# A change to a kernel

A Trainium2 kernel in raw Bass. Each change is traced through the code before it is run; then its result is given, and at the end why.

## The inputs

From the reference program:

~~~python
kernel_name = 'mk_conv_preact_d4_conv_nchw2048_r2_3e54d6'
~~~

The reference program's inputs, by name, type and shape:

~~~text
x: float32 [4, 1024, 32, 32]
L0_conv_cfc_w: float32 [1024, 3]
L0_conv_bn_w: float32 [1024]
L0_conv_bn_b: float32 [1024]
L1_conv_cfc_w: float32 [1024, 3]
L1_conv_bn_w: float32 [1024]
L1_conv_bn_b: float32 [1024]
L2_conv_cfc_w: float32 [1024, 3]
L2_conv_bn_w: float32 [1024]
L2_conv_bn_b: float32 [1024]
L3_conv_conv_w: float32 [1024, 1024, 1, 9]
L3_conv_conv_b: float32 [1024]
L3_conv_prelu_a: float32 []
~~~

## The kernel

This version passes the check below. Parts that the changes do not touch are left out, as marked.

~~~python
import concourse.bass as bass
from concourse import mybir
from contextlib import ExitStack
import itertools
def gated_norm_and_column_scan_kernel(nc, x_cols, w_t, gate_params, conv_bias, prelu_slope, out_cols):
    fp32 = mybir.dt.float32
    fp32r = mybir.dt.float32r
    bf16 = mybir.dt.bfloat16
    i32 = mybir.dt.int32
    ALU = mybir.AluOpType
    ACT = mybir.ActivationFunctionType
    AX = mybir.AxisListType
    P, CT, COLS, NH = x_cols.shape
    N = 4
    H = NH // N
    C = CT * P
    PIX = H * COLS
    LAYERS = gate_params.shape[1]
    GROUP = C // 32
    NSTAT = 3
    MEDIAN_RANK = C * NSTAT // 2 - 1
    GN_EPS = 1e-5
    BN_DIV = 1.0 / (1.0 + 1e-5) ** 0.5
    HALF = C // 2
    STEPS = 2 * (COLS - 1)
    SEARCH_LO, SEARCH_WIDTH = -149 / 256, 2.0
    MARKS = P // N
    CELLS = [32, 32, 32, 32, 16]
    ROUNDS = len(CELLS)
    STEP = [SEARCH_WIDTH / 32 ** (k + 1) for k in range(ROUNDS - 1)]
    STEP.append(STEP[-1] / CELLS[-1])
    VALUES = NSTAT * CT
    SPREAD = VALUES * P
    ACT_SHARE = SPREAD // 2
    BIG = 1e30
    COPY_COL = COLS - 4
    WARM_UPS = 11
    ctx = ExitStack()
    with ctx:
        def sb(name, shape, dt=fp32):
            return ctx.enter_context(nc.sbuf_tensor(name, shape, dt))
        def pb(name, shape, dt=fp32):
            return ctx.enter_context(nc.psum_tensor(name, shape, dt))
        def sem(name):
            return ctx.enter_context(nc.semaphore(name))
        x_sb = sb("x_sb", [P, CT, COLS, NH])
        w_hi = sb("w_hi", [P, CT, C], fp32r)
        landing = ExitStack()
        w_raw = landing.enter_context(nc.sbuf_tensor("w_raw", [P, CT, C], fp32))
# ... lines 50 to 52 left out
        ident = sb("ident", [P, P])
        a_scale = sb("a_scale", [P, N, CT])
        a_shift = sb("a_shift", [P, N, CT])
# ... lines 56 to 62 left out
        def tmp(name, shape, dt=fp32):
            return scratch.enter_context(nc.sbuf_tensor(name, shape, dt))
        bn_parts = tmp("bn_parts", [P, CT, N, 2, 6])
        half_max = tmp("half_max", [P, 2, N, CT])
        mean_div = tmp("mean_div", [P, N, CT])
        mean_var = tmp("mean_var", [P, N, CT, 2])
        stat = tmp("stat", [P, N, NSTAT, CT])
        unit = tmp("unit", [P, N, NSTAT, CT])
        tall = tmp("tall", [P, N, NSTAT, CT])
        cube = tmp("cube", [P, N, NSTAT + 1, CT])
        below_flags = tmp("below_flags", [P, SPREAD - ACT_SHARE], mybir.dt.uint8)
        params = tmp("params", [P, LAYERS, NSTAT + 2, CT])
        group_ones = tmp("group_ones", [P, P])
        ones_bf = tmp("ones_bf", [P, P], bf16)
        ones = tmp("ones", [P, P])
# ... lines 78 to 80 left out
        thr = tmp("thr", [P, ROUNDS])
        advance = tmp("advance", [P, ROUNDS])
        base = tmp("base", [P, ROUNDS + 1])
        last_step = tmp("last_step", [P, N])
        lo_by_image = tmp("lo_by_image", [P, N])
        below = tmp("below", [P, ROUNDS])
        balance = tmp("balance", [P, ROUNDS])
        excess = tmp("excess", [P, 1])
        under = tmp("under", [P, 1], bf16)
        under_steps = tmp("under_steps", [P, 2, N], bf16)
        spread = tmp("spread", [P, 2, N, VALUES])
        tops = tmp("tops", [P, 2 * N])
        middle = tmp("middle", [2 * N, 1])
        fold = tmp("fold", [2 * N, N])
        halves = tmp("halves", [2 * N, N])
        rstd = tmp("rstd", [P, 2, N, CT])
        var = tmp("var", [P, 2, N, CT])
        t1 = tmp("t1", [P, 2, N, CT])
        t2 = tmp("t2", [P, 2, N, CT])
        gate = tmp("gate", [P, N, CT])
        grow = tmp("grow", [P, N, CT])
        pull = tmp("pull", [P, N, CT])
        scaled = tmp("scaled", [P, N, CT])
        scratch.close()
        s_hi = sb("s_hi", [P, CT, NH], fp32r)
        s_lo = sb("s_lo", [P, CT, NH], fp32r)
        act_buf = sb("act_buf", [P, HALF])
        spreading = ExitStack()
        ps_values = spreading.enter_context(nc.psum_tensor("ps_values", [P, SPREAD], fp32))
# ... lines 110 to 113 left out
        ps_turn = [ps_turns[:, r * 512:(r + 1) * 512] for r in range(2)]
        ps_below = pb("ps_below", [P, 2 * 512])
        ps_group = pb("ps_group", [P, 512])
        ps_means = ps_group[:, 0:N * CT]
        ps_cell = ps_group[:, 64:65]
        ps_floors = ps_group[:, 128:128 + 2 * N]
        ps_second = pb("ps_second", [P, 512])
        ps_var = ps_second[:, 0:N * CT]
        ps_mid = ps_second[:, 64:64 + P]
        ps_med = ps_second[:, 256:256 + N]
        ps_warm = ps_below[:, 0:512]
# ... lines 125 to 135 left out
        means_asked = sem("means_asked")
        means_given = sem("means_given")
        vars_asked = sem("vars_asked")
        vars_given = sem("vars_given")
        consts_ready = sem("consts_ready")
        unit_ready = sem("unit_ready")
        dve_copied = sem("dve_copied")
        act_copied = sem("act_copied")
        pool_copied = sem("pool_copied")
        x_back = sem("x_back")
        spread_low = sem("spread_low")
# ... lines 147 to 150 left out
        act_counted = sem("act_counted")
        below_ready = sem("below_ready")
# ... lines 153 to 157 left out
        median_ready = sem("median_ready")
# ... lines 159 to 181 left out
        block = ctx.enter_context(nc.Block())
        W_LOADS = 2 * CT
        MASKS = 4
        CONSTS = 4 + ROUNDS - 1
        def w_half(tile, h):
            return tile[:, h // 2, (h % 2) * HALF:(h % 2 + 1) * HALF]
        def over_rows(v, cts=CT):
            return v[:, :, :].rearrange("p n c -> p c n").unsqueeze(3).broadcast_to([P, cts, N, H])
        def column(w, ct0=0, cts=CT):
            return x_sb[:, ct0:ct0 + cts, bass.ds(w, 1), :].rearrange("p c w m -> p c (w m)")
        def by_image(col):
            return col.rearrange("p c (n h) -> p c n h", n=N)
        waste = [t[:, :].rearrange("p (w h) -> p w h", w=COLS) for t in (ps_prods, ps_turns)]
        def vector_images(ct):
            return 2 - ct % 2
        act_passes = 1 + sum(2 * (N - vector_images(ct)) for ct in range(CT))
        def copies(k, c0):
            col = x_sb[:, c0:c0 + 4, COPY_COL + k, :].rearrange("p c (n j) -> p c n j", n=N)
            each = unit[:, :, k, c0:c0 + 4].rearrange("p n c -> p c n").unsqueeze(3).broadcast_to([P, 4, N, MARKS])
            return col, each
        act_signs = stage[:, 0:ACT_SHARE // 2].bitcast(bf16)
        stage_col = stage[:, :].rearrange("p (c m) -> p c m", c=CT)
        spare_col = column(COLS - 1)
        @block.sync
        def _(sp):
            for ct in range(CT):
                for b in range(2):
                    cols = slice(b * COLS // 2, (b + 1) * COLS // 2)
                    sp.dma_start(x_sb[:, ct, cols, :], x_cols[:, ct, cols, :]).then_inc(x_loaded[ct][b], 16)
            for ct in range(CT):
                sp.dma_start(w_raw[:, ct, :], w_t[:, ct, :]).then_inc(w_loaded[ct], 16)
# ... lines 213 to 235 left out
        def _(pool):
# ... lines 237 to 253 left out
            pool.tensor_scalar(blocks_bf[:, :], group_ones[:, :], float(GROUP), 0.0, ALU.mult, ALU.add)\
                .then_inc(consts_ready, 1)
            image_of = group_ones[:, :].rearrange("p (n j) -> p n j", n=N)[:, :, 0]
            pool.tensor_scalar(last_step[:, :], image_of, GROUP * STEP[-1], 0.0, ALU.mult, ALU.add)\
                .then_inc(consts_ready, 1)
            pool.iota(places[:, :], [[-MARKS, N]], base=1, channel_multiplier=1,
                      allow_small_or_imprecise_dtypes=True).then_inc(masks_started, 1)
            pool.wait_ge(masks_started, 4)
            pool.tensor_tensor(places[:, :], places[:, :], image_of, ALU.mult).then_inc(masks_started, 1)
            pool.wait_ge(masks_started, 5)
            pool.tensor_tensor(places[:, 0:2], places[:, 0:2], places[:, 2:4], ALU.add).then_inc(masks_started, 1)
# ... lines 265 to 288 left out
            w_halves = iter(range(W_LOADS))
            def split_low():
                for h in itertools.islice(w_halves, 1):
                    pool.wait_ge(w_hi_done, h // 2 + 1)
                    pool.tensor_tensor(w_half(w_lo, h), w_half(w_raw, h), w_half(w_hi, h).bitcast(fp32), ALU.subtract)\
                        .then_inc(w_lo_done, 1)
            for layer in range(LAYERS):
                pool.wait_ge(unit_ready, 2 * layer + 2)
                pool.tensor_copy(*copies(2, 4)).then_inc(pool_copied, 1)
                pool.wait_ge(spread_high, layer + 1)
                if layer > 0:
                    split_low()
                split_low()
                for k in range(1, ROUNDS):
                    pool.wait_ge(thr_ready, layer * (ROUNDS - 1) + k)
                    pool.tensor_tensor(base[:, k + 1:k + 2], thr[:, k:k + 1], advance[:, k:k + 1], ALU.add)\
                        .then_inc(base_ready, 1)
                    if k == ROUNDS - 1:
                        pool.wait_ge(base_ready, (layer + 1) * (ROUNDS - 1))
                        firsts = ident[:, :].rearrange("p (n j) -> p n j", n=N)[:, :, 0]
                        pool.tensor_scalar(lo_by_image[:, :], firsts, base[:, ROUNDS:ROUNDS + 1], 0.0, ALU.mult, ALU.add)\
# ... lines 310 to 319 left out
        def _(act):
# ... lines 321 to 326 left out
            def plane_sum(n, ct, func, out, **affine):
                nonlocal passes
                if passes >= 2:
                    act.wait_ge(act_summed, passes - 1)
                act.activation(waste[passes % 2], x_sb[:, ct, :, n * H:(n + 1) * H], func,
                               accum_out=out, **affine).then_inc(act_summed, 1)
                passes += 1
# ... lines 334 to 347 left out
            def split_high(count):
                for ct in itertools.islice(w_tiles, count):
                    act.wait_ge(w_loaded[ct], 16)
                    act.activation(w_hi[:, ct, :], w_raw[:, ct, :], ACT.Copy).then_inc(w_hi_done, 1)
            def count_signs(layer, k):
                act.activation(act_signs, ps_values[:, 0:ACT_SHARE], ACT.Sign, bias=thr[:, k:k + 1], scale=-1.0,
                               accum_out=balance[:, k:k + 1]).then_inc(act_counted, 1)
            split_high(3)
            act.wait_ge(consts_ready, CONSTS)
            for layer in range(LAYERS):
                act.wait_ge(unit_ready, 2 * layer + 1)
                for c0 in (0, 4):
                    act.activation(*copies(0, c0), ACT.Copy).then_inc(act_copied, 1)
                act.wait_ge(unit_ready, 2 * layer + 2)
                act.activation(*copies(2, 0), ACT.Copy).then_inc(act_copied, 1)
                act.wait_ge(spread_low, layer + 1)
                if layer > 0:
                    act.wait_ge(act_counted, layer * ROUNDS)
                count_signs(layer, 0)
                for k in range(1, ROUNDS):
                    act.wait_ge(thr_ready, layer * (ROUNDS - 1) + k)
                    act.wait_ge(act_counted, layer * ROUNDS + k)
                    count_signs(layer, k)
                act.wait_ge(logits_ready, layer + 1)
# ... lines 372 to 397 left out
        def _(pe):
            pe.wait_ge(masks_ready, MASKS)
            pe.wait_ge(consts_ready, CONSTS)
            def keep_warm(count, bank):
                for _ in range(count):
                    pe.matmul(bank[:, :], ones_bf[:, :], ones_bf[:, :].unsqueeze(1).broadcast_to([P, 4, P]), start=True, stop=True)
            pe.wait_ge(act_summed, act_passes - 4)
            keep_warm(10, ps_warm)
            for layer in range(LAYERS + 1):
                pe.wait_ge(means_asked, layer + 1)
                pe.matmul(ps_means, group_ones[:, :], stat[:, :, 0, :], start=True, stop=True)\
                    .then_inc(means_given, 1)
                keep_warm(1, ps_warm)
                pe.wait_ge(vars_asked, layer + 1)
                pe.matmul(ps_var, group_ones[:, :], t1[:, 0, :, :].rearrange("p n c -> p (n c)"),
                          start=True, stop=True).then_inc(vars_given, 1)
                if layer == LAYERS:
                    break
                keep_warm(8, ps_warm)
                for s in range(VALUES):
                    k, c = divmod(s, CT)
                    if s == 0:
                        pe.wait_ge(act_copied, 3 * layer + 1)
                    if s == 4:
                        pe.wait_ge(act_copied, 3 * layer + 2)
                    if s == 8:
                        pe.wait_ge(dve_copied, 2 * layer + 1)
                    if s == 12:
                        pe.wait_ge(dve_copied, 2 * layer + 2)
                    if s == 16:
                        pe.wait_ge(act_copied, 3 * layer + 3)
                    if s == 20:
                        pe.wait_ge(pool_copied, layer + 1)
                    last = pe.transpose(ps_values[:, s * P:(s + 1) * P], x_sb[:, c, COPY_COL + k, :], ident[:, :])
                    if s == ACT_SHARE // P - 1:
                        last.then_inc(spread_low, 1)
                last.then_inc(spread_high, 1)
                keep_warm(3, ps_second)
                for k in range(ROUNDS - 1):
                    pe.wait_ge(under_ready, layer * (ROUNDS - 1) + k + 1)
                    pe.matmul(ps_cell, blocks_bf[:, :], under[:, :], start=True, stop=True).then_inc(cells_counted, 1)
                    if k < ROUNDS - 2:
                        keep_warm(4, ps_second)
                pe.wait_ge(lo_ready, layer + 1)
                pe.matmul(ps_floors, ones[:, :], lo_by_image[:, :].unsqueeze(1).broadcast_to([P, 2, N]),
                          start=True, stop=False)
                pe.wait_ge(below_ready, layer + 1)
                pe.matmul(ps_floors, ones_bf[:, :], under_steps[:, :, :].rearrange("p u n -> p (u n)"),
                          start=False, stop=True).then_inc(floors_ready, 1)
                pe.wait_ge(tops_ready, layer + 1)
                pe.matmul(ps_mid[0:2 * N, 0:P], tops[:, :], ident[:, :], start=True, stop=True)\
                    .then_inc(tops_turned, 1)
                pe.wait_ge(median_ready, layer + 1)
                pe.matmul(ps_med, ones[0:2 * N, :], halves[:, :], start=True, stop=True)\
                    .then_inc(median_spread, 1)
                keep_warm(4, ps_warm)
            pe.wait_ge(w_lo_done, W_LOADS)
            for _ in range(WARM_UPS):
                pe.matmul(ps_warm, w_hi[:, 0, 0:P], w_hi[:, 0, 0:HALF], start=True, stop=True)
            def unit_products(c, k, between=None):
                w_cols = slice(c * HALF, (c + 1) * HALF)
                pe.matmul(ps_prod[c], s_hi[:, k, :], w_hi[:, k, w_cols], start=(k == 0), stop=False)
                if between:
                    between()
                pe.matmul(ps_prod[c], s_hi[:, k, :], w_lo[:, k, w_cols], start=False, stop=False)
                return pe.matmul(ps_prod[c], s_lo[:, k, :], w_hi[:, k, w_cols],
                                 start=False, stop=(k == CT - 1))
            def turn(r, copies):
                pe.wait_ge(raw_copied, copies)
                for j in range(2):
                    q = 2 * r + j
                    last = pe.transpose(ps_turn[r][:, j * P:(j + 1) * P], act_buf[:, q * P:(q + 1) * P], ident[:, :])
                last.then_inc(transposed, 1)
# ... lines 471 to 500 left out
        def _(dve):
            links = [0]
            def link(ins):
                links[0] += 1
                ins.then_inc(dve_link, 1)
                dve.wait_ge(dve_link, links[0])
            def rsqrt(out, a, u, v):
                link(dve.tensor_scalar(out.bitcast(i32), a.bitcast(i32), -0.5, float(0x5F3759DF), ALU.mult, ALU.add))
                for _ in range(3):
                    link(dve.tensor_tensor(u, out, out, ALU.mult))
                    link(dve.scalar_tensor_tensor(v, u, -0.5, a, ALU.mult, ALU.mult))
                    link(dve.scalar_tensor_tensor(out, v, 1.5, out, ALU.add, ALU.mult))
            group_var, plane_var = var[:, 0, :, :], var[:, 1, :, :]
            group_rstd, plane_rstd = rstd[:, 0, :, :], rstd[:, 1, :, :]
            for ct in range(CT):
# ... lines 516 to 525 left out
                                             x_sb[:, ct, cols, :].rearrange("p w (n h) -> p n w h", n=N),
                                             AX.XY, ALU.max)
            link(last)
            dve.tensor_tensor(stat[:, :, 1, :], half_max[:, 0, :, :], half_max[:, 1, :, :], ALU.max)
            dve.wait_ge(act_summed, act_passes)
            dve.tensor_copy(stat[:, :, 0, :], mean_var[:, :, :, 0]).then_inc(means_asked, 1)
            dve.tensor_scalar(plane_var, mean_var[:, :, :, 1], PIX / (PIX - 1.0), 1e-30, ALU.mult, ALU.max)
            dve.memset(a_scale[:, :, :], 1.0)
            link(dve.memset(a_shift[:, :, :], 0.0))
            dve.wait_ge(masks_ready, MASKS)
            dve.wait_ge(consts_ready, CONSTS)
            dve.wait_ge(params_loaded, 48)
            dve.wait_ge(folded, 2 * LAYERS + 2)
            dve.tensor_tensor(fold[:, :], ident[0:2 * N, 0:N], ident[0:2 * N, N:2 * N], ALU.add)
            def group_norm(layer):
                if layer > 0:
                    dve.tensor_tensor(plane_var, stat[:, :, 2, :], stat[:, :, 2, :], ALU.mult)
                dve.wait_ge(means_given, layer + 1)
                means = ps_means.rearrange("p (n c) -> p n c", n=N)
                link(dve.tensor_tensor(unit[:, :, 0:2, :], stat[:, :, 0:2, :],
                                       means.unsqueeze(2).broadcast_to([P, N, 2, CT]), ALU.subtract))
                link(dve.tensor_tensor(t2[:, 0, :, :], unit[:, :, 0, :], unit[:, :, 0, :], ALU.mult))
                dve.scalar_tensor_tensor(t1[:, 0, :, :], plane_var, (PIX - 1.0) / PIX, t2[:, 0, :, :],
                                         ALU.mult, ALU.add).then_inc(vars_asked, 1)
                if layer > 0:
                    link(dve.tensor_tensor(pull[:, :, :], pull[:, :, :], grow[:, :, :], ALU.mult))
                    dve.tensor_tensor(a_scale[:, :, :], a_scale[:, :, :], scaled[:, :, :], ALU.add)
                    link(dve.tensor_tensor(a_shift[:, :, :], a_shift[:, :, :], pull[:, :, :], ALU.add))
                link(dve.tensor_tensor(pull[:, :, :], a_shift[:, :, :], means, ALU.subtract))
                dve.wait_ge(vars_given, layer + 1)
                link(dve.tensor_scalar(group_var.rearrange("p n c -> p (n c)"), ps_var,
                                       GN_EPS, None, ALU.add))
                if layer > 0:
                    rsqrt(group_rstd, group_var, t1[:, 0, :, :], t2[:, 0, :, :])
                else:
                    both = "p a n c -> p (a n c)"
                    rsqrt(*(t[:, :, :, :].rearrange(both) for t in (rstd, var, t1, t2)))
                    link(dve.tensor_tensor(stat[:, :, 2, :], plane_var, plane_rstd, ALU.mult))
            def median(layer):
                values = unit[:, :, :, :].rearrange("p n k c -> p n (k c)")
                dve.wait_ge(spread_high, layer + 1)
                for k in range(ROUNDS):
                    if k > 0:
                        dve.wait_ge(thr_ready, layer * (ROUNDS - 1) + k)
                    link(dve.tensor_scalar(below_flags[:, :], ps_values[:, ACT_SHARE:SPREAD], thr[:, k:k + 1],
                                           ACT_SHARE / 2 - MEDIAN_RANK - 0.25, ALU.is_lt, ALU.add,
                                           accum_out=below[:, k:k + 1]))
                    dve.wait_ge(act_counted, layer * ROUNDS + k + 1)
                    if k < ROUNDS - 1:
                        dve.scalar_tensor_tensor(under[:, :], below[:, k:k + 1], -2.0, balance[:, k:k + 1],
                                                 ALU.mult, ALU.is_ge).then_inc(under_ready, 1)
                        if k > 0:
                            dve.wait_ge(base_ready, layer * (ROUNDS - 1) + k)
                        dve.wait_ge(cells_counted, layer * (ROUNDS - 1) + k + 1)
                        dve.scalar_tensor_tensor(thr[:, k + 1:k + 2], ps_cell, STEP[k], base[:, k + 1:k + 2],
                                                 ALU.mult, ALU.add).then_inc(thr_ready, 1)
                last = ROUNDS - 1
                link(dve.scalar_tensor_tensor(excess[:, :], balance[:, last:last + 1], 0.5, below[:, last:last + 1],
                                              ALU.mult, ALU.add))
                for upper in range(2):
                    ins = dve.scalar_tensor_tensor(under_steps[:, upper, :], excess[:, :].broadcast_to([P, N]),
                                                   float(upper), last_step[:, :], ALU.is_le, ALU.mult)
                ins.then_inc(below_ready, 1)
                dve.wait_ge(floors_ready, layer + 1)
                floors = ps_floors.rearrange("p (u n) -> p u n", u=2)
                each = values.unsqueeze(1).broadcast_to([P, 2, N, VALUES])
                link(dve.tensor_tensor(spread[:, :, :, :], each,
                                       floors.unsqueeze(3).broadcast_to([P, 2, N, VALUES]), ALU.is_lt))
                link(dve.scalar_tensor_tensor(spread[:, :, :, :], spread[:, :, :, :], -BIG, each,
                                              ALU.mult, ALU.subtract))
                dve.tensor_reduce(tops[:, :].rearrange("p (u n) -> p u n", u=2), spread[:, :, :, :], AX.X, ALU.max)\
                    .then_inc(tops_ready, 1)
                dve.wait_ge(tops_turned, layer + 1)
                link(dve.tensor_reduce(middle[:, :], ps_mid[0:2 * N, 0:P], AX.X, ALU.max))
                dve.tensor_scalar(halves[:, :], fold[:, :], middle[:, 0:1], -0.5, ALU.mult, ALU.mult)\
                    .then_inc(median_ready, 1)
                dve.wait_ge(median_spread, layer + 1)
            for layer in range(LAYERS):
                dve.tensor_copy(cube[:, :, NSTAT, :],
                                params[:, layer, NSTAT + 1, :].unsqueeze(1).broadcast_to([P, N, CT]))
                group_norm(layer)
                dve.tensor_tensor(unit[:, :, 0:2, :], unit[:, :, 0:2, :],
                                  group_rstd.unsqueeze(2).broadcast_to([P, N, 2, CT]), ALU.mult).then_inc(unit_ready, 1)
                dve.tensor_tensor(unit[:, :, 2, :], stat[:, :, 2, :], group_rstd, ALU.mult).then_inc(unit_ready, 1)
                dve.wait_ge(unit_ready, 2 * layer + 1)
                for c0 in (0, 4):
                    dve.tensor_copy(*copies(1, c0)).then_inc(dve_copied, 1)
                median(layer)
                link(dve.tensor_tensor(tall[:, :, :, :].rearrange("p n k c -> p n (k c)"),
                                       unit[:, :, :, :].rearrange("p n k c -> p n (k c)"),
# ... lines 616 to 620 left out
                dve.tensor_reduce(gate[:, :, :], cube[:, :, :, :].rearrange("p n k c -> p n c k"), AX.X, ALU.add)\
                    .then_inc(logits_ready, 1)
                dve.wait_ge(gates_ready, layer + 1)
                link(dve.tensor_tensor(tall[:, :, :, :], unit[:, :, :, :],
                                       gate[:, :, :].unsqueeze(2).broadcast_to([P, N, NSTAT, CT]), ALU.mult))
                dve.tensor_tensor(stat[:, :, :, :], stat[:, :, :, :], tall[:, :, :, :], ALU.add)\
                    .then_inc(means_asked, 1)
                link(dve.tensor_tensor(grow[:, :, :], gate[:, :, :], group_rstd, ALU.mult))
                dve.tensor_tensor(scaled[:, :, :], a_scale[:, :, :], grow[:, :, :], ALU.mult)
            group_norm(LAYERS)
            dve.tensor_tensor(g_scale[:, :, :], a_scale[:, :, :], group_rstd, ALU.mult).then_inc(gates_folded, 1)
            link(dve.tensor_tensor(g_shift[:, :, :], pull[:, :, :], group_rstd, ALU.mult))
            def norm_column(w, count):
                dve.tensor_tensor(by_image(column(w)), by_image(column(w)), over_rows(g_scale), ALU.mult)\
                    .then_inc(norm_scaled, 1)
                dve.wait_ge(norm_scaled, count + 1)
                dve.tensor_tensor(by_image(column(w)), by_image(column(w)), over_rows(g_shift), ALU.add)\
                    .then_inc(norm_ready, 1)
            def state_high(w, ct0, nth):
                dve.wait_ge(column_added, nth)
                dve.tensor_scalar(s_hi[:, ct0:ct0 + 2, :], column(w, ct0, 2), 1.0, None, ALU.mult)\
                    .then_inc(hi_written, 1)
            def state_low(w, ct0, nth):
                dve.wait_ge(hi_written, nth)
                dve.tensor_tensor(s_lo[:, ct0:ct0 + 2, :], column(w, ct0, 2),
                                  s_hi[:, ct0:ct0 + 2, :].bitcast(fp32), ALU.subtract).then_inc(state_ready, 1)
            def scan_step(i, w, last=False):
                for c in range(2):
                    def add_above(r):
                        y = act_buf[:, r * 256:(r + 1) * 256].rearrange("p (c m) -> p c m", c=2)
                        col = column(w, 4 * c + 2 * r, 2)
                        dve.wait_ge(biased, i * 4 + (2 * c + r + 1))
                        dve.scalar_tensor_tensor(col, y, 0.0, col, ALU.max, ALU.add).then_inc(above_added, 1)
                    def add_below(r):
                        below = ps_below[:, r * 512:r * 512 + 256].rearrange("p (c m) -> p c m", c=2)
                        col = column(w, 4 * c + 2 * r, 2)
                        dve.wait_ge(above_added, i * 4 + (2 * c + r + 1))
                        dve.wait_ge(negated, i * 4 + (2 * c + r + 1))
                        dve.scalar_tensor_tensor(col, below, neg_slope[:, 0:1], col, ALU.mult, ALU.add)\
                            .then_inc(column_added, 1)
# ... lines 661 to 679 left out
            def gated_column(nth):
                dve.wait_ge(x_again, nth * 16)
                dve.tensor_tensor(by_image(stage_col), by_image(stage_col), over_rows(a_scale), ALU.mult)\
                    .then_inc(out_scaled, 1)
                dve.wait_ge(out_scaled, nth)
                dve.tensor_tensor(by_image(stage_col), by_image(stage_col), over_rows(a_shift), ALU.add)\
                    .then_inc(out_shifted, 1)
            def output_column(w, nth, pairs):
                dve.wait_ge(state_ready, pairs)
                dve.wait_ge(out_shifted, nth)
                dve.tensor_tensor(column(w), column(w), stage_col, ALU.add).then_inc(out_ready, 1)
# ... lines 691 to 715 left out
def kernel(x, L0_conv_cfc_w, L0_conv_bn_w, L0_conv_bn_b, L1_conv_cfc_w, L1_conv_bn_w, L1_conv_bn_b,
# ... lines 717 to 735 left out
    args = [nc.dram_tensor(name, a.shape, mybir.dt.from_np(a.dtype), kind="ExternalInput").ap()
            for name, a in arrays.items()]
    out = nc.dram_tensor("out_cols", (w, p, ct * n * h), mybir.dt.float32, kind="ExternalOutput").ap()
# ... lines 739 to 742 left out
~~~

## The check

Each version is built for the chip and then run in the instruction-level simulator with its race detector on. The run must end, and the outputs must be finite and agree with the reference within bounds. A version can fail by a data race, a semaphore race, a deadlock, NaN or inf, wrong values, a read of memory that it has not written, or a refusal by the build. The simulator fills memory that was never written with NaN and refuses most reads of bytes that still belong to an earlier tile.

## Change 1, to the kernel above

~~~diff
--- before.py
+++ after.py
@@ -20,6 +20,8 @@
     NSTAT = 3
     MEDIAN_RANK = C * NSTAT // 2 - 1
     GN_EPS = 1e-5
+    FIRST_PULL, FIRST_SPAN = 0.703952253, 2.38924456
+    THIRD = 0.375
     BN_DIV = 1.0 / (1.0 + 1e-5) ** 0.5
     HALF = C // 2
     STEPS = 2 * (COLS - 1)
@@ -66,7 +68,8 @@
         half_max = tmp("half_max", [P, 2, N, CT])
         mean_div = tmp("mean_div", [P, N, CT])
         mean_var = tmp("mean_var", [P, N, CT, 2])
-        stat = tmp("stat", [P, N, NSTAT, CT])
+        cent = tmp("cent", [P, 1 + NSTAT, N, CT])
+        grown = tmp("grown", [P, 2, N, CT])
         unit = tmp("unit", [P, N, NSTAT, CT])
         tall = tmp("tall", [P, N, NSTAT, CT])
         cube = tmp("cube", [P, N, NSTAT + 1, CT])
@@ -81,7 +84,8 @@
         thr = tmp("thr", [P, ROUNDS])
         advance = tmp("advance", [P, ROUNDS])
         base = tmp("base", [P, ROUNDS + 1])
-        last_step = tmp("last_step", [P, N])
+        last_step = tmp("last_step", [P, 2, N])
+        ranks = tmp("ranks", [P, 2, N])
         lo_by_image = tmp("lo_by_image", [P, N])
         below = tmp("below", [P, ROUNDS])
         balance = tmp("balance", [P, ROUNDS])
@@ -92,7 +96,6 @@
         tops = tmp("tops", [P, 2 * N])
         middle = tmp("middle", [2 * N, 1])
         fold = tmp("fold", [2 * N, N])
-        halves = tmp("halves", [2 * N, N])
         rstd = tmp("rstd", [P, 2, N, CT])
         var = tmp("var", [P, 2, N, CT])
         t1 = tmp("t1", [P, 2, N, CT])
@@ -101,6 +104,7 @@
         grow = tmp("grow", [P, N, CT])
         pull = tmp("pull", [P, N, CT])
         scaled = tmp("scaled", [P, N, CT])
+        pulled = tmp("pulled", [P, N, CT])
         scratch.close()
         s_hi = sb("s_hi", [P, CT, NH], fp32r)
         s_lo = sb("s_lo", [P, CT, NH], fp32r)
@@ -114,8 +118,9 @@
         ps_turn = [ps_turns[:, r * 512:(r + 1) * 512] for r in range(2)]
         ps_below = pb("ps_below", [P, 2 * 512])
         ps_group = pb("ps_group", [P, 512])
-        ps_means = ps_group[:, 0:N * CT]
-        ps_cell = ps_group[:, 64:65]
+        ps_pair = ps_group[:, 0:2 * N * CT]
+        ps_means = ps_group[:, N * CT:2 * N * CT]
+        ps_cell = ps_group[:, 96:97]
         ps_floors = ps_group[:, 128:128 + 2 * N]
         ps_second = pb("ps_second", [P, 512])
         ps_var = ps_second[:, 0:N * CT]
@@ -182,7 +187,7 @@
         block = ctx.enter_context(nc.Block())
         W_LOADS = 2 * CT
         MASKS = 4
-        CONSTS = 4 + ROUNDS - 1
+        CONSTS = 6 + ROUNDS - 1
         def w_half(tile, h):
             return tile[:, h // 2, (h % 2) * HALF:(h % 2 + 1) * HALF]
         def over_rows(v, cts=CT):
@@ -195,10 +200,12 @@
         def vector_images(ct):
             return 2 - ct % 2
         act_passes = 1 + sum(2 * (N - vector_images(ct)) for ct in range(CT))
-        def copies(k, c0):
-            col = x_sb[:, c0:c0 + 4, COPY_COL + k, :].rearrange("p c (n j) -> p c n j", n=N)
-            each = unit[:, :, k, c0:c0 + 4].rearrange("p n c -> p c n").unsqueeze(3).broadcast_to([P, 4, N, MARKS])
+        def copies(k, c0, c1):
+            cts = c1 - c0
+            col = x_sb[:, c0:c1, COPY_COL + k, :].rearrange("p c (n j) -> p c n j", n=N)
+            each = unit[:, :, k, c0:c1].rearrange("p n c -> p c n").unsqueeze(3).broadcast_to([P, cts, N, MARKS])
             return col, each
+        SPLITS = [(0, 2), (2, 4), (4, CT)]
         act_signs = stage[:, 0:ACT_SHARE // 2].bitcast(bf16)
         stage_col = stage[:, :].rearrange("p (c m) -> p c m", c=CT)
         spare_col = column(COLS - 1)
@@ -254,8 +261,10 @@
             pool.tensor_scalar(blocks_bf[:, :], group_ones[:, :], float(GROUP), 0.0, ALU.mult, ALU.add)\
                 .then_inc(consts_ready, 1)
             image_of = group_ones[:, :].rearrange("p (n j) -> p n j", n=N)[:, :, 0]
-            pool.tensor_scalar(last_step[:, :], image_of, GROUP * STEP[-1], 0.0, ALU.mult, ALU.add)\
-                .then_inc(consts_ready, 1)
+            pool.tensor_scalar(last_step[:, :, :], image_of.unsqueeze(1).broadcast_to([P, 2, N]), GROUP * STEP[-1], 0.0,
+                               ALU.mult, ALU.add).then_inc(consts_ready, 1)
+            for upper in range(2):
+                pool.memset(ranks[:, upper, :], float(upper)).then_inc(consts_ready, 1)
             pool.iota(places[:, :], [[-MARKS, N]], base=1, channel_multiplier=1,
                       allow_small_or_imprecise_dtypes=True).then_inc(masks_started, 1)
             pool.wait_ge(masks_started, 4)
@@ -294,10 +303,9 @@
                         .then_inc(w_lo_done, 1)
             for layer in range(LAYERS):
                 pool.wait_ge(unit_ready, 2 * layer + 2)
-                pool.tensor_copy(*copies(2, 4)).then_inc(pool_copied, 1)
+                pool.tensor_copy(*copies(2, 4, CT)).then_inc(pool_copied, 1)
+                split_low()
                 pool.wait_ge(spread_high, layer + 1)
-                if layer > 0:
-                    split_low()
                 split_low()
                 for k in range(1, ROUNDS):
                     pool.wait_ge(thr_ready, layer * (ROUNDS - 1) + k)
@@ -356,10 +364,10 @@
             act.wait_ge(consts_ready, CONSTS)
             for layer in range(LAYERS):
                 act.wait_ge(unit_ready, 2 * layer + 1)
-                for c0 in (0, 4):
-                    act.activation(*copies(0, c0), ACT.Copy).then_inc(act_copied, 1)
+                for c0, c1 in SPLITS:
+                    act.activation(*copies(0, c0, c1), ACT.Copy).then_inc(act_copied, 1)
                 act.wait_ge(unit_ready, 2 * layer + 2)
-                act.activation(*copies(2, 0), ACT.Copy).then_inc(act_copied, 1)
+                act.activation(*copies(2, 0, 4), ACT.Copy).then_inc(act_copied, 1)
                 act.wait_ge(spread_low, layer + 1)
                 if layer > 0:
                     act.wait_ge(act_counted, layer * ROUNDS)
@@ -403,54 +411,58 @@
                     pe.matmul(bank[:, :], ones_bf[:, :], ones_bf[:, :].unsqueeze(1).broadcast_to([P, 4, P]), start=True, stop=True)
             pe.wait_ge(act_summed, act_passes - 4)
             keep_warm(10, ps_warm)
+            flat = "p n c -> p (n c)"
             for layer in range(LAYERS + 1):
                 pe.wait_ge(means_asked, layer + 1)
-                pe.matmul(ps_means, group_ones[:, :], stat[:, :, 0, :], start=True, stop=True)\
-                    .then_inc(means_given, 1)
-                keep_warm(1, ps_warm)
-                pe.wait_ge(vars_asked, layer + 1)
-                pe.matmul(ps_var, group_ones[:, :], t1[:, 0, :, :].rearrange("p n c -> p (n c)"),
-                          start=True, stop=True).then_inc(vars_given, 1)
+                if layer == 0:
+                    pe.matmul(ps_means, group_ones[:, :], cent[:, 1, :, :].rearrange(flat), start=True, stop=True)\
+                        .then_inc(means_given, 1)
+                    keep_warm(2, ps_warm)
+                    pe.wait_ge(vars_asked, 1)
+                    pe.matmul(ps_var, group_ones[:, :], cent[:, 0, :, :].rearrange(flat), start=True, stop=True)\
+                        .then_inc(vars_given, 1)
+                else:
+                    pe.matmul(ps_pair, group_ones[:, :], grown[:, :, :, :].rearrange("p a n c -> p (a n c)"),
+                              start=True, stop=True).then_inc(means_given, 1)
                 if layer == LAYERS:
                     break
                 keep_warm(8, ps_warm)
-                for s in range(VALUES):
-                    k, c = divmod(s, CT)
-                    if s == 0:
-                        pe.wait_ge(act_copied, 3 * layer + 1)
-                    if s == 4:
-                        pe.wait_ge(act_copied, 3 * layer + 2)
-                    if s == 8:
-                        pe.wait_ge(dve_copied, 2 * layer + 1)
-                    if s == 12:
-                        pe.wait_ge(dve_copied, 2 * layer + 2)
-                    if s == 16:
-                        pe.wait_ge(act_copied, 3 * layer + 3)
-                    if s == 20:
+                s = 0
+                for k, (c0, c1) in [(k, piece) for piece in SPLITS for k in range(2)] + [(2, (0, 4)), (2, (4, CT))]:
+                    if k == 0:
+                        pe.wait_ge(act_copied, 4 * layer + SPLITS.index((c0, c1)) + 1)
+                    elif k == 1:
+                        pe.wait_ge(dve_copied, 3 * layer + SPLITS.index((c0, c1)) + 1)
+                    elif c0 == 0:
+                        pe.wait_ge(act_copied, 4 * layer + 4)
+                    else:
                         pe.wait_ge(pool_copied, layer + 1)
-                    last = pe.transpose(ps_values[:, s * P:(s + 1) * P], x_sb[:, c, COPY_COL + k, :], ident[:, :])
-                    if s == ACT_SHARE // P - 1:
-                        last.then_inc(spread_low, 1)
+                    for c in range(c0, c1):
+                        last = pe.transpose(ps_values[:, s * P:(s + 1) * P], x_sb[:, c, COPY_COL + k, :], ident[:, :])
+                        s += 1
+                        if s == -(-ACT_SHARE // P):
+                            last.then_inc(spread_low, 1)
                 last.then_inc(spread_high, 1)
                 keep_warm(3, ps_second)
                 for k in range(ROUNDS - 1):
                     pe.wait_ge(under_ready, layer * (ROUNDS - 1) + k + 1)
                     pe.matmul(ps_cell, blocks_bf[:, :], under[:, :], start=True, stop=True).then_inc(cells_counted, 1)
-                    if k < ROUNDS - 2:
-                        keep_warm(4, ps_second)
+                    keep_warm(4, ps_second)
                 pe.wait_ge(lo_ready, layer + 1)
                 pe.matmul(ps_floors, ones[:, :], lo_by_image[:, :].unsqueeze(1).broadcast_to([P, 2, N]),
                           start=True, stop=False)
                 pe.wait_ge(below_ready, layer + 1)
                 pe.matmul(ps_floors, ones_bf[:, :], under_steps[:, :, :].rearrange("p u n -> p (u n)"),
                           start=False, stop=True).then_inc(floors_ready, 1)
+                keep_warm(4, ps_warm)
                 pe.wait_ge(tops_ready, layer + 1)
                 pe.matmul(ps_mid[0:2 * N, 0:P], tops[:, :], ident[:, :], start=True, stop=True)\
                     .then_inc(tops_turned, 1)
+                keep_warm(1, ps_warm)
                 pe.wait_ge(median_ready, layer + 1)
-                pe.matmul(ps_med, ones[0:2 * N, :], halves[:, :], start=True, stop=True)\
+                pe.matmul(ps_med, middle[:, 0:1].broadcast_to([2 * N, P]), fold[:, :], start=True, stop=True)\
                     .then_inc(median_spread, 1)
-                keep_warm(4, ps_warm)
+                keep_warm(8, ps_warm)
             pe.wait_ge(w_lo_done, W_LOADS)
             for _ in range(WARM_UPS):
                 pe.matmul(ps_warm, w_hi[:, 0, 0:P], w_hi[:, 0, 0:HALF], start=True, stop=True)
@@ -505,11 +517,14 @@
                 ins.then_inc(dve_link, 1)
                 dve.wait_ge(dve_link, links[0])
             def rsqrt(out, a, u, v):
-                link(dve.tensor_scalar(out.bitcast(i32), a.bitcast(i32), -0.5, float(0x5F3759DF), ALU.mult, ALU.add))
-                for _ in range(3):
-                    link(dve.tensor_tensor(u, out, out, ALU.mult))
-                    link(dve.scalar_tensor_tensor(v, u, -0.5, a, ALU.mult, ALU.mult))
-                    link(dve.scalar_tensor_tensor(out, v, 1.5, out, ALU.add, ALU.mult))
+                link(dve.tensor_scalar(out.bitcast(i32), a.bitcast(i32), -0.5, float(0x5F1FFFF9), ALU.mult, ALU.add))
+                link(dve.tensor_tensor(u, out, out, ALU.mult))
+                link(dve.scalar_tensor_tensor(v, u, -THIRD * FIRST_PULL, a, ALU.mult, ALU.mult))
+                link(dve.scalar_tensor_tensor(out, v, THIRD * FIRST_PULL * FIRST_SPAN, out, ALU.add, ALU.mult))
+                link(dve.tensor_tensor(u, out, out, ALU.mult))
+                link(dve.scalar_tensor_tensor(v, u, -1.0 / THIRD ** 2, a, ALU.mult, ALU.mult))
+                link(dve.scalar_tensor_tensor(u, v, 10.0 / 3.0, v, ALU.add, ALU.mult))
+                link(dve.scalar_tensor_tensor(out, u, 5.0, out, ALU.add, ALU.mult))
             group_var, plane_var = var[:, 0, :, :], var[:, 1, :, :]
             group_rstd, plane_rstd = rstd[:, 0, :, :], rstd[:, 1, :, :]
             for ct in range(CT):
@@ -526,9 +541,9 @@
                                              x_sb[:, ct, cols, :].rearrange("p w (n h) -> p n w h", n=N),
                                              AX.XY, ALU.max)
             link(last)
-            dve.tensor_tensor(stat[:, :, 1, :], half_max[:, 0, :, :], half_max[:, 1, :, :], ALU.max)
+            dve.tensor_tensor(cent[:, 2, :, :], half_max[:, 0, :, :], half_max[:, 1, :, :], ALU.max)
             dve.wait_ge(act_summed, act_passes)
-            dve.tensor_copy(stat[:, :, 0, :], mean_var[:, :, :, 0]).then_inc(means_asked, 1)
+            dve.tensor_copy(cent[:, 1, :, :], mean_var[:, :, :, 0]).then_inc(means_asked, 1)
             dve.tensor_scalar(plane_var, mean_var[:, :, :, 1], PIX / (PIX - 1.0), 1e-30, ALU.mult, ALU.max)
             dve.memset(a_scale[:, :, :], 1.0)
             link(dve.memset(a_shift[:, :, :], 0.0))
@@ -536,31 +551,44 @@
             dve.wait_ge(consts_ready, CONSTS)
             dve.wait_ge(params_loaded, 48)
             dve.wait_ge(folded, 2 * LAYERS + 2)
-            dve.tensor_tensor(fold[:, :], ident[0:2 * N, 0:N], ident[0:2 * N, N:2 * N], ALU.add)
-            def group_norm(layer):
-                if layer > 0:
-                    dve.tensor_tensor(plane_var, stat[:, :, 2, :], stat[:, :, 2, :], ALU.mult)
+            link(dve.tensor_tensor(fold[:, :], ident[0:2 * N, 0:N], ident[0:2 * N, N:2 * N], ALU.add))
+            dve.tensor_scalar(fold[:, :], fold[:, :], -0.5, None, ALU.mult)
+            def first_norm():
+                dve.wait_ge(means_given, 1)
+                means = ps_means.rearrange("p (n c) -> p n c", n=N)
+                link(dve.tensor_tensor(cent[:, 1:3, :, :], cent[:, 1:3, :, :],
+                                       means.unsqueeze(1).broadcast_to([P, 2, N, CT]), ALU.subtract))
+                link(dve.tensor_tensor(t2[:, 0, :, :], cent[:, 1, :, :], cent[:, 1, :, :], ALU.mult))
+                dve.scalar_tensor_tensor(cent[:, 0, :, :], plane_var, (PIX - 1.0) / PIX, t2[:, 0, :, :],
+                                         ALU.mult, ALU.add).then_inc(vars_asked, 1)
+                dve.tensor_scalar(pull[:, :, :], means, -1.0, None, ALU.mult)
+                dve.wait_ge(vars_given, 1)
+                link(dve.tensor_scalar(group_var.rearrange("p n c -> p (n c)"), ps_var, GN_EPS, None, ALU.add))
+                both = "p a n c -> p (a n c)"
+                rsqrt(*(t[:, :, :, :].rearrange(both) for t in (rstd, var, t1, t2)))
+                link(dve.tensor_tensor(cent[:, 3, :, :], plane_var, plane_rstd, ALU.mult))
+            def next_norm(layer):
+                by_two = grow[:, :, :].unsqueeze(1).broadcast_to([P, 2, N, CT])
+                link(dve.tensor_tensor(grow[:, :, :], gate[:, :, :], group_rstd, ALU.mult))
+                link(dve.scalar_tensor_tensor(grown[:, :, :, :], by_two, 1.0, cent[:, 0:2, :, :], ALU.add, ALU.mult))
+                dve.scalar_tensor_tensor(grown[:, 0, :, :], grow[:, :, :], 1.0, grown[:, 0, :, :], ALU.add, ALU.mult)\
+                    .then_inc(means_asked, 1)
+                dve.tensor_tensor(pulled[:, :, :], pull[:, :, :], grow[:, :, :], ALU.mult)
+                link(dve.tensor_tensor(scaled[:, :, :], a_scale[:, :, :], grow[:, :, :], ALU.mult))
+                dve.tensor_tensor(pull[:, :, :], pull[:, :, :], pulled[:, :, :], ALU.add)
+                dve.scalar_tensor_tensor(cent[:, 2:4, :, :], by_two, 1.0, cent[:, 2:4, :, :], ALU.add, ALU.mult)
                 dve.wait_ge(means_given, layer + 1)
-                means = ps_means.rearrange("p (n c) -> p n c", n=N)
-                link(dve.tensor_tensor(unit[:, :, 0:2, :], stat[:, :, 0:2, :],
-                                       means.unsqueeze(2).broadcast_to([P, N, 2, CT]), ALU.subtract))
-                link(dve.tensor_tensor(t2[:, 0, :, :], unit[:, :, 0, :], unit[:, :, 0, :], ALU.mult))
-                dve.scalar_tensor_tensor(t1[:, 0, :, :], plane_var, (PIX - 1.0) / PIX, t2[:, 0, :, :],
-                                         ALU.mult, ALU.add).then_inc(vars_asked, 1)
-                if layer > 0:
-                    link(dve.tensor_tensor(pull[:, :, :], pull[:, :, :], grow[:, :, :], ALU.mult))
-                    dve.tensor_tensor(a_scale[:, :, :], a_scale[:, :, :], scaled[:, :, :], ALU.add)
-                    link(dve.tensor_tensor(a_shift[:, :, :], a_shift[:, :, :], pull[:, :, :], ALU.add))
-                link(dve.tensor_tensor(pull[:, :, :], a_shift[:, :, :], means, ALU.subtract))
-                dve.wait_ge(vars_given, layer + 1)
-                link(dve.tensor_scalar(group_var.rearrange("p n c -> p (n c)"), ps_var,
-                                       GN_EPS, None, ALU.add))
-                if layer > 0:
-                    rsqrt(group_rstd, group_var, t1[:, 0, :, :], t2[:, 0, :, :])
-                else:
-                    both = "p a n c -> p (a n c)"
-                    rsqrt(*(t[:, :, :, :].rearrange(both) for t in (rstd, var, t1, t2)))
-                    link(dve.tensor_tensor(stat[:, :, 2, :], plane_var, plane_rstd, ALU.mult))
+                squares, means = (ps_pair.rearrange("p (a n c) -> p a n c", a=2, n=N)[:, a, :, :] for a in range(2))
+                link(dve.tensor_scalar(t2[:, 0, :, :], means, 1.0, None, ALU.mult))
+                link(dve.scalar_tensor_tensor(t1[:, 0, :, :], t2[:, 0, :, :], -1.0, t2[:, 0, :, :], ALU.mult, ALU.mult))
+                link(dve.scalar_tensor_tensor(group_var, t1[:, 0, :, :], GN_EPS, squares, ALU.add, ALU.add))
+                dve.tensor_tensor(a_scale[:, :, :], a_scale[:, :, :], scaled[:, :, :], ALU.add)
+                dve.tensor_tensor(a_shift[:, :, :], a_shift[:, :, :], pulled[:, :, :], ALU.add)
+                dve.tensor_tensor(pull[:, :, :], pull[:, :, :], means, ALU.subtract)
+                if layer < LAYERS:
+                    dve.tensor_tensor(cent[:, 1, :, :], grown[:, 1, :, :], means, ALU.subtract)
+                    dve.tensor_tensor(cent[:, 2, :, :], cent[:, 2, :, :], means, ALU.subtract)
+                rsqrt(group_rstd, group_var, t1[:, 0, :, :], t2[:, 0, :, :])
             def median(layer):
                 values = unit[:, :, :, :].rearrange("p n k c -> p n (k c)")
                 dve.wait_ge(spread_high, layer + 1)
@@ -574,6 +602,13 @@
                     if k < ROUNDS - 1:
                         dve.scalar_tensor_tensor(under[:, :], below[:, k:k + 1], -2.0, balance[:, k:k + 1],
                                                  ALU.mult, ALU.is_ge).then_inc(under_ready, 1)
+                        if layer > 0 and k == 0:
+                            dve.tensor_tensor(t1[:, 0, :, :], cent[:, 1, :, :], cent[:, 1, :, :], ALU.mult)
+                        if layer > 0 and k == 1:
+                            dve.scalar_tensor_tensor(t2[:, 0, :, :], cent[:, 3, :, :], (PIX - 1.0) / PIX,
+                                                     cent[:, 3, :, :], ALU.mult, ALU.mult)
+                        if layer > 0 and k == 2:
+                            dve.tensor_tensor(cent[:, 0, :, :], t1[:, 0, :, :], t2[:, 0, :, :], ALU.add)
                         if k > 0:
                             dve.wait_ge(base_ready, layer * (ROUNDS - 1) + k)
                         dve.wait_ge(cells_counted, layer * (ROUNDS - 1) + k + 1)
@@ -582,10 +617,8 @@
                 last = ROUNDS - 1
                 link(dve.scalar_tensor_tensor(excess[:, :], balance[:, last:last + 1], 0.5, below[:, last:last + 1],
                                               ALU.mult, ALU.add))
-                for upper in range(2):
-                    ins = dve.scalar_tensor_tensor(under_steps[:, upper, :], excess[:, :].broadcast_to([P, N]),
-                                                   float(upper), last_step[:, :], ALU.is_le, ALU.mult)
-                ins.then_inc(below_ready, 1)
+                dve.scalar_tensor_tensor(under_steps[:, :, :], ranks[:, :, :], excess[:, 0:1], last_step[:, :, :],
+                                         ALU.is_ge, ALU.mult).then_inc(below_ready, 1)
                 dve.wait_ge(floors_ready, layer + 1)
                 floors = ps_floors.rearrange("p (u n) -> p u n", u=2)
                 each = values.unsqueeze(1).broadcast_to([P, 2, N, VALUES])
@@ -596,20 +629,21 @@
                 dve.tensor_reduce(tops[:, :].rearrange("p (u n) -> p u n", u=2), spread[:, :, :, :], AX.X, ALU.max)\
                     .then_inc(tops_ready, 1)
                 dve.wait_ge(tops_turned, layer + 1)
-                link(dve.tensor_reduce(middle[:, :], ps_mid[0:2 * N, 0:P], AX.X, ALU.max))
-                dve.tensor_scalar(halves[:, :], fold[:, :], middle[:, 0:1], -0.5, ALU.mult, ALU.mult)\
-                    .then_inc(median_ready, 1)
+                dve.tensor_reduce(middle[:, :], ps_mid[0:2 * N, 0:P], AX.X, ALU.max).then_inc(median_ready, 1)
                 dve.wait_ge(median_spread, layer + 1)
             for layer in range(LAYERS):
                 dve.tensor_copy(cube[:, :, NSTAT, :],
                                 params[:, layer, NSTAT + 1, :].unsqueeze(1).broadcast_to([P, N, CT]))
-                group_norm(layer)
-                dve.tensor_tensor(unit[:, :, 0:2, :], unit[:, :, 0:2, :],
-                                  group_rstd.unsqueeze(2).broadcast_to([P, N, 2, CT]), ALU.mult).then_inc(unit_ready, 1)
-                dve.tensor_tensor(unit[:, :, 2, :], stat[:, :, 2, :], group_rstd, ALU.mult).then_inc(unit_ready, 1)
+                if layer == 0:
+                    first_norm()
+                else:
+                    next_norm(layer)
+                dve.tensor_tensor(unit[:, :, 0:2, :].rearrange("p n k c -> p k n c"), cent[:, 1:3, :, :],
+                                  group_rstd.unsqueeze(1).broadcast_to([P, 2, N, CT]), ALU.mult).then_inc(unit_ready, 1)
+                dve.tensor_tensor(unit[:, :, 2, :], cent[:, 3, :, :], group_rstd, ALU.mult).then_inc(unit_ready, 1)
                 dve.wait_ge(unit_ready, 2 * layer + 1)
-                for c0 in (0, 4):
-                    dve.tensor_copy(*copies(1, c0)).then_inc(dve_copied, 1)
+                for c0, c1 in SPLITS:
+                    dve.tensor_copy(*copies(1, c0, c1)).then_inc(dve_copied, 1)
                 median(layer)
                 link(dve.tensor_tensor(tall[:, :, :, :].rearrange("p n k c -> p n (k c)"),
                                        unit[:, :, :, :].rearrange("p n k c -> p n (k c)"),
@@ -621,13 +655,7 @@
                 dve.tensor_reduce(gate[:, :, :], cube[:, :, :, :].rearrange("p n k c -> p n c k"), AX.X, ALU.add)\
                     .then_inc(logits_ready, 1)
                 dve.wait_ge(gates_ready, layer + 1)
-                link(dve.tensor_tensor(tall[:, :, :, :], unit[:, :, :, :],
-                                       gate[:, :, :].unsqueeze(2).broadcast_to([P, N, NSTAT, CT]), ALU.mult))
-                dve.tensor_tensor(stat[:, :, :, :], stat[:, :, :, :], tall[:, :, :, :], ALU.add)\
-                    .then_inc(means_asked, 1)
-                link(dve.tensor_tensor(grow[:, :, :], gate[:, :, :], group_rstd, ALU.mult))
-                dve.tensor_tensor(scaled[:, :, :], a_scale[:, :, :], grow[:, :, :], ALU.mult)
-            group_norm(LAYERS)
+            next_norm(LAYERS)
             dve.tensor_tensor(g_scale[:, :, :], a_scale[:, :, :], group_rstd, ALU.mult).then_inc(gates_folded, 1)
             link(dve.tensor_tensor(g_shift[:, :, :], pull[:, :, :], group_rstd, ALU.mult))
             def norm_column(w, count):
~~~

### Trace

1. Hunks in order.
- Constants `FIRST_PULL`, `FIRST_SPAN`, `THIRD`.
- SBUF: `stat` gives way to `cent` [P,4,N,CT] and `grown` [P,2,N,CT]; `last_step` widens; `ranks` and `pulled` are added; `halves` goes.
- PSUM: `ps_pair` columns 0:64 of `ps_group`, `ps_means` 32:64, `ps_cell` 96:97.
- `CONSTS` becomes 6 + ROUNDS - 1.
- `copies` takes c0, c1; `SPLITS` has three pieces.
- Pool: wide `last_step`, two `ranks` memsets, `split_low` twice before the rounds in every layer.
- ACT: four copies per layer.
- PE: new mean/variance matmuls, reordered transposes, more `keep_warm`, `ps_med` from `middle` and `fold`.
- DVE: new `rsqrt`, `first_norm`/`next_norm`, a `cent[:, 0]` refresh inside `median`, one-instruction `under_steps`, three copies.

2. Sizes. NH = 128 (the transposes fill P rows), P = 128, N = 4, CT = 8, C = 1024, ROUNDS = 5, VALUES = 24, SPREAD = 3072, ACT_SHARE = 1536. `ps_pair` is 64 columns; `ps_cell` at 96 and `ps_floors` at 128:136 are disjoint from it, all in one bank.

3. Space. Scratch changes by cent 512 + grown 256 - stat 384 + last_step 16 + ranks 32 - halves 16 + pulled 128 = 544 B per partition before padding. `x_sb` (if COLS is 32) and two weight-sized buffers take 196608 B of the roughly 212992 usable. Lines 50 to 52, 56 to 62 and 78 to 80 are left out, so the full total cannot be formed. It is tight, and no overflow is shown.

4. `consts_ready`. Two memsets add two increments, and `CONSTS` rises from 8 to 10. ACT, PE and DVE wait for the full count, so `ranks` and `last_step` are written before DVE reads them.

5. Copy semaphores, layer 0. ACT gives 1, 2, 3 for `SPLITS` and 4 for `copies(2, 0, 4)`; PE waits for 1, 2, 3 and 4. DVE gives 1, 2, 3. In layer 1 the waits start at 5 and 4, matching `4 * layer` and `3 * layer`. Pool stays one per layer.
Transposes: pieces of 2, 2, 2, 2, 4, 4, 4, 4 sum to 24. `s == -(-ACT_SHARE // P)` is s = 12 after the increment, so columns 0:1536 are done when `spread_low` rises, as before. ACT reads banks 0-2 while PE fills banks 3-5: no shared bank. The new order only permutes values, and a median count does not depend on that; the per-image floors are later compared with `unit` itself.

6. Does the earlier `split_low` deadlock? In layer l the two halves before the rounds are 6l and 6l+1, needing `w_hi_done` 3l+1. The old code, from layer 1 on, used 6l-1 and 6l there, whose later half also needed 3l+1. ACT runs no `split_high` between its `unit_ready` wait and its `logits_ready` wait, so the old wait, which blocked `base_ready` and hence the rounds, had to be met by ACT work already ahead of that layer. The new wait needs the same value from the same work. No cycle.

7. Can `keep_warm` destroy live PSUM? `ps_values` is six banks inside `spreading`; with `ps_below`, `ps_group` and `ps_second` it would need ten, so part of it must share storage with later tensors, plausibly `ps_below`, which holds `ps_warm`. The new `keep_warm(4, ps_warm)` follows the wait on `below_ready`. DVE raises that after its own linked last count and after `dve.wait_ge(act_counted, layer * ROUNDS + k + 1)` at k = 4. Both readers of `ps_values` have finished. The extra one after `tops_turned` and the eight at the layer's end come later still.
The unconditional `keep_warm(4, ps_second)` after k = 3 comes before `ps_mid` and after every printed read of `ps_var`; lines 616 to 620 are left out, but they precede the `logits_ready` increment, hence the next layer. In layer 0 the two warm matmuls use the bank already warmed by the ten.

8. `ps_group` across engines. DVE's last read of `means` is before `rsqrt` in `next_norm`; PE next writes this bank for `ps_cell` after `under_ready`, which is later in DVE's chain. No collision. The `ps_floors` pair (start=True, then start=False) has nothing in `ps_group` between its halves, so the Trainium skill's rule that a first matmul clears the whole bank's bits does no harm.

9. `first_norm`. `cent[:, 1]` is copied with `means_asked`; PE reads it; DVE overwrites it only after `means_given`. `cent[:, 0]` is complete before `vars_asked`; PE waits for that. `cent[:, 2]` comes from `half_max`, `cent[:, 3]` from `plane_var * plane_rstd`. All four slots are written before `next_norm(1)`.

10. `next_norm`, dependencies. `grow` is linked before `grown`; `grown` is linked before its slot 0 is scaled again; that instruction increments `means_asked`, after slot 1. `pulled` comes before the linked `scaled`, so `pull + pulled` reads finished data. The `cent[:, 2:4]` scaling and the `pull` add are followed by the linked `t2` copy before they are reread. Later writes to `a_scale`, `pull` and `cent` are followed by the links in `rsqrt` before `unit`, `g_scale` or `g_shift` use them. Could PE still be reading `grown` when it is rewritten? The preceding layer waited on `means_given`. Totals: `means_asked` reaches LAYERS + 1, as PE expects.

11. Algebra. The old update is mean + (mean - M)·grow, so the centred value scales by 1 + grow: that is `grown[:, 1]`. Squares scale twice. Variance is squares - means² + eps, matching `group_var`. `pull` = a_shift - M becomes pull(1 + grow) - means, matching. `cent[:, 3]` scales without centring.
In `median`, layer > 0: t1 at k = 0, t2 at k = 1, their sum at k = 2, with the linked count of rounds 1 and 2 between. k runs 0 to 3, so all three execute; layer 0 already has `cent[:, 0]`.

12. `rsqrt`. After the first correction `out` is 0.375·y1. Then v = -a·y1² = -h, u = h² - 10h/3, and the result is y1(1.875 - 1.25h + 0.375h²), the third-order step. A first error near 1e-3 falls to about 1e-9, so the missing third iteration is covered. Every line is linked.

13. Operands. `group_var` has one PSUM input, `squares`; the square of `means` uses the SBUF copy `t2`, respecting the Trainium skill's warning that a second PSUM input reads as zeros. `under_steps`: ranks ≥ excess equals the old excess ≤ upper. `ps_med` uses `middle` broadcast with step 0 as the stationary [8,128] and `fold` already scaled by -0.5, the same sum as before; `fold` is linked before scaling, and `middle`'s reduce raises `median_ready` itself. The Trainium skill's fast-weight-load step range includes 0, though that path excludes fp32.

14. Scratch reuse by `s_hi`, `s_lo`, `act_buf`. PE's last scratch reads are `grown` and `group_ones` in its final matmul, which DVE awaits through `means_given`; later warm-ups read only `w_hi`.

15. Weighing. No fault follows from the printed lines. The riskiest new access is `keep_warm(4, ps_warm)` over banks that may hold `ps_values`, closed by `pe.wait_ge(below_ready, layer + 1)`. Residual doubt lies in the tight SBUF total and unseen waits. The forecast is a pass.

Verdict before the run: it passes the check (chance of passing: 83 in 100).

### Result

The version passed the check. It also gave the right result on a Trainium2 chip.

## Why change 1 passed

A near version failed with a data race:

~~~text
PsumBankConflict: PSUM bank conflict (core 0): Activation READ(ps_values) and the earlier PE WRITE(ps_values) both use PSUM bank 3, partitions 0-31, and nothing orders them: the earlier instruction is PE instruction #38 and engine Activation is only synchronized with PE instructions through #35.
Prior Instruction I-564 :  PE Matmult out=[dt.float32@ps_values_set+1920:[[3072, 128], [1, 128]]] in=[dt.float32@ident_set:[[128, 128], [1, 128]], dt.float32@x_sb_set+32384:[[32768, 128], [1, 128]]] start_tensor_calc=True stop_tensor_calc=True is_transpose=True tile_size=(128, 128) tile_position=(0, 0) 
[cut]
~~~

From that version to this one:

~~~diff
--- before.py
+++ after.py
@@ -34,5 +34,5 @@
     VALUES = NSTAT * CT
     SPREAD = VALUES * P
-    ACT_SHARE = 25 * P // 2
+    ACT_SHARE = SPREAD // 2
     BIG = 1e30
     COPY_COL = COLS - 4
~~~

The place that the near version breaks is the overlap of ACT's Sign count with the later transposes into `ps_values`. ACT starts after `spread_low`, which PE raises at `if s == -(-ACT_SHARE // P)`. With `ACT_SHARE = SPREAD // 2` = 1536, that is the twelfth transpose. `ps_values[:, 0:ACT_SHARE]` then ends exactly at a bank edge: three banks of 512 fp32 columns. The remaining twelve transposes write columns 1536:3072, banks 3 to 5, which ACT does not read.

The near version's `25 * P // 2` is 1600. `spread_low` then rises at the thirteenth transpose, so every column that ACT reads is already written, yet columns 1536:1600 lie in bank 3. The transpose at `ps_values_set+1920` is the sixteenth, columns 1920:2048, also in bank 3, and nothing orders it before ACT's read. The message agrees: PE #38 is three past #35, as the sixteenth transpose is three past the thirteenth. It names the PE write; that the ACT read is the Sign of `count_signs` is likely.

The deciding rule is by bank and 32-partition quadrant, not by address. The message applies it, and the Trainium skill's PSUM page states that a TensorE write and a ScalarE read colliding there raise an error. The near version on a chip: not run.

The trace in hindsight. The forecast was right. Step 5 decided it: it put `spread_low` after twelve transposes, columns 0:1536, and closed with "ACT reads banks 0-2 while PE fills banks 3-5", which is the boundary the near version crosses. Step 15 named `keep_warm(4, ps_warm)` as the riskiest access instead; the near run does not test that one, and `below_ready` orders it.

Recounted: 544 B of scratch growth, `CONSTS` 8 to 10, 24 transposes, the `split_low` waits before the rounds at 3l+1, and the `rsqrt` coefficients 1.875, 1.25 and 0.375.

Step 3 (the SBUF total) and step 7 (which tensors share storage with `ps_values`) leaned on left-out lines. The pass settles that the kernel fits.

To carry over. When a change moves the split of a PSUM tensor between a reader and a still-running PE writer, check that the split falls on a 512-column fp32 bank edge, not only that the columns read have been written.
